# A change to a kernel

A Trainium2 kernel in raw Bass. Each change is traced through the code before it is run; then its result is given, and at the end why.

## The inputs

From the reference program:

~~~python
kernel_name = 'mk_seq_preln_d1_jaxref_r8_c82277'
_drawn_inputs = setup_inputs
def setup_inputs(seed: int=0):
    np.random.seed(seed)
    _w = jnp.asarray
    def _L0_attn_setup():
        import jax, jax.numpy as jnp
        import numpy as np
        D_ATT_IN = 128
        NUM_HEADS = 16
        D_Q = 64
        D_V = 64
        D_MODEL = 128
        def _trunc_normal(key, shape, std):
            return jax.random.truncated_normal(key, -3.0, 3.0, shape, dtype=jnp.float32) * std
        key = jax.random.key(seed)
        k_x, k_q, k_k, k_v, k_o = jax.random.split(key, 5)
        def init_w(k, out_f, in_f):
            s = np.sqrt(2.0 / (in_f + out_f))
            return _trunc_normal(k, (out_f, in_f), s)
        return {'in_features': jax.random.normal(k_x, (4, 256, D_ATT_IN), dtype=jnp.float32), 'w_q': init_w(k_q, NUM_HEADS * D_Q, D_ATT_IN), 'w_k': init_w(k_k, NUM_HEADS * D_Q, D_ATT_IN), 'w_v': init_w(k_v, NUM_HEADS * D_V, D_ATT_IN), 'w_o': init_w(k_o, D_MODEL, NUM_HEADS * D_V)}
    _L0_attn_in = _L0_attn_setup()
    def _L0_ffn_setup():
        import jax, jax.numpy as jnp
        import numpy as np
        E, K, D, H = (8, 2, 128, 256)
        B, S = (1, 128)
        def _grouped_swiglu(x_sorted, counts, w1, w2, w3):
            if hasattr(jax.lax, 'ragged_dot'):
                gs = counts.astype(jnp.int32)
                h = jax.nn.silu(jax.lax.ragged_dot(x_sorted, w1, gs)) * jax.lax.ragged_dot(x_sorted, w3, gs)
                return jax.lax.ragged_dot(h, w2, gs)
            pos = jnp.arange(x_sorted.shape[0])
            eid = jnp.searchsorted(jnp.cumsum(counts), pos, side='right')
            out = jnp.zeros((x_sorted.shape[0], w2.shape[-1]), x_sorted.dtype)
            for e in range(w1.shape[0]):
                xm = jnp.where((eid == e)[:, None], x_sorted, 0.0)
                he = jax.nn.silu(xm @ w1[e]) * (xm @ w3[e])
                out = out + he @ w2[e]
            return out
        key = jax.random.key(seed)
        k0, k1, k2, k3, k4 = jax.random.split(key, 5)
        sD = 1.0 / np.sqrt(D)
        sH = 1.0 / np.sqrt(H)
        return {'hidden_states': jax.random.normal(k0, (B, S, D), jnp.float32), 'gate_w': jax.random.normal(k1, (E, D), jnp.float32) * sD, 'w1': jax.random.normal(k2, (E, D, H), jnp.float32) * sD, 'w2': jax.random.normal(k3, (E, H, D), jnp.float32) * sH, 'w3': jax.random.normal(k4, (E, D, H), jnp.float32) * sD}
    _L0_ffn_in = _L0_ffn_setup()
    _d = {'L0_attn_in_features': _L0_attn_in['in_features'], 'L0_attn_w_q': _L0_attn_in['w_q'], 'L0_attn_w_k': _L0_attn_in['w_k'], 'L0_attn_w_v': _L0_attn_in['w_v'], 'L0_attn_w_o': _L0_attn_in['w_o'], 'L0_ffn_gate_w': _L0_ffn_in['gate_w'], 'L0_ffn_w1': _L0_ffn_in['w1'], 'L0_ffn_w2': _L0_ffn_in['w2'], 'L0_ffn_w3': _L0_ffn_in['w3']}
    _x0 = _d['L0_attn_in_features']
    _d['L0_attn_in_features'] = jax.random.normal(jax.random.fold_in(jax.random.key(seed), 1), (4, 1024, 128), dtype=_x0.dtype)
    del _x0
    return _d
def setup_inputs(seed=0):
    import zlib
    import numpy as np
    out = dict(_drawn_inputs(seed))
    spreads = {}
    factors = {}
    for name, (base, spread) in spreads.items():
        noise = np.random.default_rng([zlib.crc32(name.encode()), seed]).standard_normal(out[name].shape)
        drawn = base * np.exp(spread * noise) if base else spread * noise
        out[name] = jnp.asarray(drawn.astype(out[name].dtype))
    for name, factor in factors.items():
        out[name] = (out[name] * factor).astype(out[name].dtype)
    return out
~~~

## The kernel

This version passes the check below. Parts that the changes do not touch are left out, as marked.

~~~python
from contextlib import ExitStack
import numpy as np
import concourse.bass as bass
from concourse import mybir
P = 128
B, S, D = 4, 1024, 128
E, H, K = 8, 256, 2
F_ATT = 1024
EPS = 1e-5
N_TOK = B * S
QT = S // P
N_TILES = B * QT
HALF_QT = QT // 2
ORDER = list(range(HALF_QT))
for _b in range(B):
    for _i in range(HALF_QT):
        late = [_b * QT + HALF_QT + _i]
        early = [(_b + 1) * QT + _i] if _b + 1 < B else []
        ORDER += late + early
assert sorted(ORDER) == list(range(N_TILES))
FC = F_ATT // P
GROUPS = [(a, 4) for a in range(0, N_TILES, 4)]
MOST = max(n for _, n in GROUPS)
NG = len(GROUPS)
ROWS_RING = 16
DMAS = (4, 5)
GROUPS_OF = {a + n: gr for gr, (a, n) in enumerate(GROUPS) for n in range(GROUPS[gr][1])}
ROW = D + 4
VG = D + E
COL_DEST, COL_W = D, D + 1
STRETCH = N_TOK + P
LANES = 8
OUT_LANES = 2 * LANES
MOST_TILES = (K * N_TOK + E * (P - 1)) // P
NT = MOST_TILES
LISTED = -(-NT // LANES) * LANES
SPARE = LISTED - K * N_TOK // P
HALF = 4
ROWS_HALF = K * P * sum(n for _, n in GROUPS[:HALF + 1])
NT0 = (ROWS_HALF - E * (P - 1)) // P // LANES * LANES
NEAR = 16
FAR, LATER = 6, 63
SOWN = 3
LEVELS = (HALF, FAR, len(GROUPS) - 1, len(GROUPS) - 1)
SEG = len(LEVELS) * E
# ... lines 46 to 49 left out
N_PARTS = 5
REST_AT = [8, 9, 10, 12, 14, 16, 18]
M0 = NT0 // LANES
XS_ROWS = E * STRETCH + SPARE * P
YB_ROWS = K * N_TOK + (E + SPARE) * P
MASK = -3.0e38
IN_RANGE = "counts add up to K * N_TOK, and the expert number of a list entry is clamped to E - 1"
WIDE = H // P * D
SET = 2 * H
LIST0 = 4
RING, AHEAD = 4, 3
LEAD, LAG = 4, 3
FIN = 4
SOW_LAG = 5
STORED = (K * P * (N_TILES - SOWN) + E * (P - 1)) // P
BY_PE = NT - STORED
NF = N_TILES // FIN
ZF = 8
CHUNKS = [(0, 2), (4, 4), (6, 4), (12, 4), (14, 4), (20, 4), (22, 4), (28, 2)]
N_EARLY, N_LATER = 5, 7
FETCH_AT = [66, 67, 68, 69, 70]
N_SOON, ADD_AT = 3, [59, 61, 63]
REST_OF = (STORED // OUT_LANES, STORED % OUT_LANES)
def pieces(c):
    a, apart = CHUNKS[c]
    return [(a, FIN)] if apart == 2 and c < NF - 1 else [(a, 2), (a + apart, 2)]
assert all(sorted(ORDER[c * FIN:(c + 1) * FIN]) == [n + i for n, z in pieces(c) for i in range(z)] for c in range(NF))
XT_LEAD, TV_LEAD, S_LEAD = 3, 2, 1
STAT1_GROUP, STAT1_EARLY = 4, 12
WARM, WARM_ON = 5, 8
NORM1_LEAD, NORM1_BY_DVE = 4, 8
PV_LAG, X1_LAG, NORM2_LAG = 1, 2, 3
ROUTE_LAG, RANK_LAG, WEIGH_LAG = 2, 3, 4
def build(nc, x, w_q, w_k, w_v, w_o, gate_w, w1, w2, w3, out):
    f32, bf16, f16 = mybir.dt.float32, mybir.dt.bfloat16, mybir.dt.float16
    i32, u32 = mybir.dt.int32, mybir.dt.uint32
    ALU, ACT, AX = mybir.AluOpType, mybir.ActivationFunctionType, mybir.AxisListType
    ds = bass.ds
    xs = nc.dram_tensor("expert_rows", (XS_ROWS, ROW), f32, kind="Internal").ap()
    yb = nc.dram_tensor("choice_rows", (YB_ROWS, D), f32, kind="Internal").ap()
    ctx = ExitStack()
    with ctx:
        def sb(name, shape, dt=f32):
            return ctx.enter_context(nc.sbuf_tensor(name, shape, dt))
        def pb(name):
            return ctx.enter_context(nc.psum_tensor(name, [P, 512], f32))
        def sem(name):
            return ctx.enter_context(nc.semaphore(name))
        X = sb("X", [P, N_TILES, VG])
        W = sb("W", [P, E * SET])
# ... lines 100 to 108 left out
        before = sb("before", [P, P], f16)
# ... lines 110 to 115 left out
        XX = sb("XX", [P, N_TILES, P])
        TL = sb("TL", [P, N_TILES, P + VG])
# ... lines 118 to 122 left out
        PT = sb("PT", [P, 2, S])
        woT = PT[:, 0, 0:FC * P].rearrange("p (c q) -> p c q", c=FC)
        MT = PT[:, 1, 0:P]
# ... lines 126 to 139 left out
        NL = len(LEVELS)
# ... lines 141 to 151 left out
        padrows = sb("padrows", [P, E + SPARE, ROW])
# ... lines 153 to 155 left out
        ysb, ycol = sb("ysb", [P, OUT_LANES, D]), sb("ycol", [P, OUT_LANES, COL_W + 1 - COL_DEST])
# ... lines 157 to 159 left out
        yf = TLf[:, 0:ZF * K * FIN * D].rearrange("p (z k i d) -> p z k i d", z=ZF, k=K, i=FIN)
        assert ZF >= NF
        pS = [ctx.enter_context(nc.psum_tensor(f"scores{i}", [P, 1024], f32)) for i in range(2)]
# ... lines 163 to 178 left out
        pt_mm, pt_ev, pv_mm, rinv_rdy, x1_rdy = sem("pt_mm"), sem("pt_ev"), sem("pv_mm"), sem("rinv_rdy"), sem("x1_rdy")
# ... lines 180 to 185 left out
        listing, list_rdy, pad0_rdy, padded = sem("listing"), sem("list_rdy"), sem("pad0_rdy"), sem("padded")
        xt_in = [sem(f"xt_in{j}") for j in range(LANES)]
        y_out = [sem(f"y_out{q}") for q in range(OUT_LANES)]
        head_mm, step_mm, xT_rdy, sil_rdy, g_rdy = (
            sem("head_mm"), sem("step_mm"), sem("xT_rdy"), sem("sil_rdy"), sem("g_rdy"))
        ycol_rdy = sem("ycol_rdy")
        Wt_rdy, y_rdy = sem("Wt_rdy"), sem("y_rdy")
        y_zero, low_rdy, lowf_rdy, pick_rdy, sown_mm = (
            sem("y_zero"), sem("low_rdy"), sem("lowf_rdy"), sem("pick_rdy"), sem("sown_mm"))
        sum2, last0, last1 = sem("sum2"), sem("last0"), sem("last1")
        assert NF - N_EARLY == LAG
        yf_in = [sem(f"yf_in{j}") for j in range(ZF)]
        sum0, sum1, out_done = sem("sum0"), sem("sum1"), sem("out_done")
        N_DESTS = 2 + (NF - 2) // 2
        N_CONST, N_PADS, M_TILES = 6, 11 + K * N_DESTS, LISTED // LANES
        ov = out.rearrange("b (i p) d -> p (b i) d", p=P)
        def is_tile(u):
            return 0 <= u < N_TILES
        def blocks(u):
            return token_tile(u) % QT + 1
        def first_key(u):
            return token_tile(u) // QT * QT
        def chunks(u):
            return sum(-(-blocks(v) // 4) for v in range(u))
        def token_tile(u):
            return ORDER[u]
        def group_at(s, lag):
            return next((gr for gr, (a, n) in enumerate(GROUPS) if a + n - 1 + lag == s), None)
        def wait(eng, semaphore, count):
            if count > 0:
                eng.wait_ge(semaphore, count)
        def has_xx(s):
            return is_tile(s + XT_LEAD)
        def has_tl(s):
            return is_tile(s + TV_LEAD)
        def n_xx(s):
            return sum(has_xx(z) for z in range(-XT_LEAD, s + 1))
        def n_tl(s):
            return sum(has_tl(z) for z in range(-TV_LEAD, s + 1))
        def wide(u):
            return blocks(u) > HALF_QT
        pX = pS[1][:, 512:]
        assert not any(wide(u) and u % 2 for u in range(N_TILES - XT_LEAD))
        RANKS = pM[:, 0:(MOST + 2) * E]
        LAST_SLOT = N_TILES - 1 + LANES
        LAST_WIDE = N_TILES - HALF_QT
        assert RANK_LAG <= LANES
        assert BY_PE <= len(pick) and STORED // OUT_LANES == (NT - 1) // OUT_LANES
        LAST = NF - 1
        yv = yb[0:K * N_TOK, :].rearrange("(k c p i) d -> p k c i d", k=K, c=NF, i=FIN)
        def projected(s):
            return pT[0] if s == 1 - TV_LEAD else pM
        def weighed(u):
            return (pO if u < N_TILES - 1 else pT[1])[:, 0:VG]
        PAIR = [0, 1, 7, 0, 1, 7, 6, 0]
        LAST_TURN = NT - LEAD
        ACC = [bank[7], bank[6]]
        def sown_at(i):
            return (ACC[0], 0) if i < SOWN - 2 else (ACC[1], (i - SOWN + 2) * D)
        def pair_bank(t):
            if t < LANES:
                return PAIR[t]
            return PAIR[LANES - RING + t % RING] if t < LAST_TURN else (t - LAST_TURN) % 2
        def pair_before(t):
            return next((n for n in range(t - 1, -1, -1) if pair_bank(n) == pair_bank(t)), None)
        assert pair_bank(LAST_TURN - 1) == 6 and pair_bank(LAST_TURN - 2) == 7 and STORED >= LAST_TURN - LAG
        assert all(pair_before(t) == t - RING for t in range(LANES, LAST_TURN + 1))
        def stores_in(eng, t0, t1):
            for q in range(OUT_LANES):
                if len(range(q, t1, OUT_LANES)) > len(range(q, t0, OUT_LANES)):
                    eng.wait_ge(y_out[q], 16 * len(range(q, t1, OUT_LANES)))
        def fetch_last(eng, k):
            eng.dma_start(yf[:, LAST, k, :, :], yv[:, k, LAST, :, :]).then_inc(yf_in[LAST], 16)
        def write_last(eng, h):
            n, z = pieces(LAST)[h]
            eng.wait_ge(last1, h + 1)
            eng.dma_start(ov[:, n:n + z, :], X[:, n:n + z, 0:D]).then_inc(out_done, 16)
        block = ctx.enter_context(nc.Block())
        @block.sync
        def _(sp):
# ... lines 266 to 276 left out
                for b, j in ((0, HALF_QT + i), (1, i)):
                    sp.dma_start(Xv[:, b, j:j + H2, :], xv[:, b, j:j + H2, :]).then_inc(arrived, 16)
            sp.dma_start(Xv[:, 1, HALF_QT:, :], xv[:, 1, HALF_QT:, :]).then_inc(x_tail, 16)
            sp.dma_start(Xv[:, 2, :, :], xv[:, 2, :, :]).then_inc(x_tail, 16)
            sp.dma_start(Xv[:, 3, :, :], xv[:, 3, :, :]).then_inc(x_far, 16)
            for half, w in enumerate((w1, w3)):
                sp.dma_start(We[:, :, half * H:(half + 1) * H], w.rearrange("e p h -> p e h")).then_inc(w_in, 16)
            sp.dma_start(w2_sb[:, :].rearrange("p (e d) -> p e d", d=D),
                         w2.rearrange("e (t p) d -> p (e t) d", p=P)).then_inc(w_in, 16)
            sp.wait_ge(pads_rdy, N_PADS)
            sp.dma_start(xs[E * STRETCH:XS_ROWS, :].rearrange("(j p) c -> p j c", p=P),
                         padrows[:, E:, :]).then_inc(padded, 16)
            for k in range(K):
                sp.dma_start(yv[:, k, LAST, :, :], padrows[:, 0:FIN, 0:D]).then_inc(y_zero, 16)
            def load(m, pads=(), between=False):
                _, firsts = nc.values_load_multi_w_load_instructions(
                    row0[0:1, ds(m * LANES, LANES)], engines=[sp.engine], min_val=0, max_val=XS_ROWS - P,
                    skip_runtime_bounds_check_because=IN_RANGE)
                for j, r in enumerate(firsts):
                    if isinstance(m, int) and m * LANES + j >= NT:
                        break
                    if not isinstance(m, int) or m >= 1:
                        sp.wait_ge(ycol_rdy, m * LANES + j - LANES + 1)
                    sp.dma_start(xt[:, j, :], xs[ds(r, P), :]).then_inc(xt_in[j], 16)
                    for e in range(j, len(pads), LANES):
                        sp.dma_start(xs[ds(pads[e], P), :], padrows[:, e, :]).then_inc(padded, 16)
                    if between:
                        after_load(m * LANES + j)
            def rows_of(groups):
                for gr in groups:
                    sp.wait_ge(scattered[gr], 16 * K * GROUPS[gr][1])
            rows_of(range(HALF + 1))
            sp.wait_ge(list_rdy, 1)
            load(0)
            with sp.Fori(1, M0 - 1) as m:
                load(m)
            sp.wait_ge(pad0_rdy, 1)
            _, starts = nc.values_load_multi_w_load_instructions(
                pad0[0:1, :], engines=[sp.engine], min_val=0, max_val=XS_ROWS - P,
                skip_runtime_bounds_check_because=IN_RANGE)
            load(M0 - 1, starts)
            rows_of(range(HALF + 1, NG))
            sp.wait_ge(padded, 16 * (E + 1))
            sp.wait_ge(list_rdy, 2)
            def fetch(c):
                for k in range(K):
                    sp.dma_start(yf[:, c, k, :, :], yv[:, k, c, :, :]).then_inc(yf_in[c], 16)
            def write(c):
                sp.wait_ge(sum1, c + 1)
                for n, z in pieces(c):
                    sp.dma_start(ov[:, n:n + z, :], X[:, n:n + z, 0:D]).then_inc(out_done, 16)
            def after_load(t):
                if t == FETCH_AT[0]:
                    for q in range(OUT_LANES):
                        sp.wait_ge(y_out[q], 16 * len(range(q, NT0 + NEAR, OUT_LANES)))
                if t in FETCH_AT:
                    fetch(FETCH_AT.index(t))
# ... lines 334 to 344 left out
            write_last(sp, 0)
            sp.wait_ge(out_done, 16 * sum(len(pieces(c)) for c in range(NF)))
        @block.gpsimd
        def _(pool):
            nc.gpsimd.memset(identf[:, :], 0.0).then_inc(const0, 1)
            pool.wait_ge(const0, 1)
            nc.gpsimd.affine_select(out=identf[:, :], in_=identf[:, :], compare_op=ALU.not_equal, fill=1.0,
                                    base=0, pattern=[[-1, P]], channel_multiplier=1).then_inc(ident_rdy, 1)
            nc.gpsimd.memset(halves[:, :], -0.5).then_inc(consts, 1)
            def rstd_1(u0):
                t = slice(u0, u0 + STAT1_GROUP)
                pool.wait_ge(ve1_rdy, u0 // STAT1_GROUP + 1)
                nc.gpsimd.tensor_tensor(rstd1[:, t], ve1[:, t], halves[:, :], ALU.pow).then_inc(rstd1_rdy, 1)
            def rstd_2(u):
                pool.wait_ge(ve2_rdy, u + 1)
                nc.gpsimd.tensor_tensor(rstd2[:, u:u + 1], ve2[:, u:u + 1], halves[:, 0:1],
                                        ALU.pow).then_inc(rstd2_rdy, 1)
            def pad_constants():
                nc.gpsimd.memset(padrows[:, :, :], 0.0).then_inc(const0, 1)
                pool.wait_ge(const0, 2)
                nc.gpsimd.iota(padrows[:, :, COL_DEST].bitcast(u32), [[P, E + SPARE]], base=K * N_TOK,
                               channel_multiplier=1).then_inc(pads_rdy, 1)
            def mask_constants():
                nc.gpsimd.memset(maskb[:, :], 0.0).then_inc(const0, 1)
                nc.gpsimd.memset(onesb[:, :], 1.0).then_inc(consts, 1)
                pool.wait_ge(const0, 3)
                pool.wait_ge(consts, 2)
                nc.gpsimd.affine_select(out=maskb[:, :], in_=maskb[:, :], compare_op=ALU.is_ge, fill=MASK,
                                        base=0, pattern=[[-1, P]], channel_multiplier=1).then_inc(consts, 1)
                nc.gpsimd.tensor_copy(identb[:, :], identf[:, :]).then_inc(consts, 1)
                nc.gpsimd.affine_select(out=before[:, :], in_=onesb[:, :], compare_op=ALU.is_gt, fill=0.0,
                                        base=0, pattern=[[1, P]], channel_multiplier=-1).then_inc(consts, 1)
                nc.gpsimd.iota(counted[:, 0, 0, :], [[STRETCH // P, E]], base=0, channel_multiplier=0,
                               allow_small_or_imprecise_dtypes=True).then_inc(consts, 1)
            def routing_constants():
                for k in range(K):
                    D_ = dests[:, :, k].bitcast(u32)
                    for c in (0, NF - 1):
                        n = CHUNKS[c][0]
                        nc.gpsimd.iota(D_[:, n:n + FIN], [[1, FIN]], base=k * N_TOK + c * FIN * P,
                                       channel_multiplier=FIN).then_inc(pads_rdy, 1)
                    for c in range(1, NF - 1, 2):
                        n = CHUNKS[c][0]
                        nc.gpsimd.iota(D_[:, n:n + 2 * FIN].rearrange("p (h c j) -> p h c j", h=2, c=2),
                                       [[2, 2], [FIN * P, 2], [1, 2]], base=k * N_TOK + c * FIN * P,
                                       channel_multiplier=FIN).then_inc(pads_rdy, 1)
                nc.gpsimd.iota(iota8[:, :], [[1, E]], base=0, channel_multiplier=0,
                               allow_small_or_imprecise_dtypes=True).then_inc(pads_rdy, 1)
# ... lines 393 to 404 left out
            def scatter(gr, u, k):
                if (u, k) == (GROUPS[gr][0], 0):
                    pool.wait_ge(row_rdy, gr + 1)
                nc.gpsimd.indirect_dma_start(
                    xs, bass.IndirectOffsetOnAxis(ap=slots[:, u, k:k + 1], axis=0),
                    rows[:, u % ROWS_RING, k, :], None).then_inc(scattered[gr], 16)
            def store(r, q):
                pool.wait_ge(y_rdy, r * OUT_LANES + q + 1)
                if not isinstance(r, int):
                    pool.sem_inc(held, 1)
                    pool.wait_ge(step_mm, r * OUT_LANES + q + 2 + LAG)
                    pool.sem_inc(held, 1)
                nc.gpsimd.indirect_dma_start(
                    yb, bass.IndirectOffsetOnAxis(ap=ycol[:, q, 0:1].bitcast(u32), axis=0),
                    ysb[:, q, :], None).then_inc(y_out[q], 16)
            waiting = []
            pad_constants()
            mask_constants()
            rstd_1(0)
            routing_constants()
            for u0 in range(STAT1_GROUP, STAT1_EARLY, STAT1_GROUP):
                rstd_1(u0)
            def await_rows(gr):
                a, n = GROUPS[gr]
                waiting.extend((gr, v, k) for v in range(a, a + n) for k in range(K))
            for s in range(N_TILES):
                u = s + STAT1_EARLY
                if is_tile(u) and u % STAT1_GROUP == STAT1_GROUP - 1:
                    rstd_1(u - STAT1_GROUP + 1)
                if waiting and (not wide(s) or s >= LAST_WIDE):
                    pool.wait_ge(xx_ev, n_xx(s))
                    scatter(*waiting.pop(0))
                if is_tile(s - X1_LAG):
# ... lines 438 to 440 left out
                if waiting:
                    pool.wait_ge(pt_ev, chunks(s + 1))
                    scatter(*waiting.pop(0))
                if waiting and is_tile(s + 1) and not wide(s):
                    pool.wait_ge(p_rdy, s + 2)
                    scatter(*waiting.pop(0))
            rstd_2(N_TILES - X1_LAG)
            scatter(*waiting.pop(0))
            rstd_2(N_TILES - 1)
            def after_tile(n):
                pool.wait_ge(step_mm, 1 + DMAS[0] * n // DMAS[1])
            turn = len(waiting)
            await_rows(NG - 1)
            for n in range(turn):
                after_tile(n)
                scatter(*waiting.pop(0))
            stored = 0
            for n in range(turn, turn + len(waiting) + NT0):
                after_tile(n)
                if (n - turn) % 5 in (0, 2) and waiting:
                    scatter(*waiting.pop(0))
                elif stored < NT0:
                    if stored == 0:
                        pool.wait_ge(y_zero, 16 * K)
                    store(stored // OUT_LANES, stored % OUT_LANES)
                    stored += 1
            with pool.Fori(NT0 // OUT_LANES, REST_OF[0] - 1) as r:
                for q in range(OUT_LANES):
                    store(r, q)
            for t in range((REST_OF[0] - 1) * OUT_LANES, STORED):
                store(t // OUT_LANES, t % OUT_LANES)
        @block.tensor
        def _(pe):
            mm = nc.tensor.matmul
            def transposes(s):
                wait(pe, xx_ev, n_xx(s - 1))
                u = s + XT_LEAD
                pe.wait_ge(xn_rdy, u + 1)
                nc.tensor.transpose(pX[:, 0:P], xn[:, u % 4, :], identf[:, :]).then_inc(xx_mm, 1)
# ... lines 480 to 492 left out
            def projections(s):
                pe.wait_ge(xx_ev, n_xx(s + TV_LEAD - XT_LEAD))
                if s > 1 - TV_LEAD:
                    wait(pe, xg_rdy, n_tl(s - 1) if s > 2 - TV_LEAD else 1)
                gr = group_at(s - 1, RANK_LAG)
                if gr is not None:
                    pe.wait_ge(place_rdy, gr + 1)
                n = token_tile(s + TV_LEAD)
                b = projected(s)
                mm(b[:, 0:P], A_sb[:, :], XX[:, n, :], start=True, stop=True)
                mm(b[:, P:P + VG + E], XX[:, n, :], M_sb[:, :], start=True, stop=True).then_inc(tl_mm, 1)
            def turn(u):
                pe.wait_ge(p_rdy, u + 1)
                if u == 0:
                    pe.wait_ge(xg_rdy, n_tl(1 - TV_LEAD))
                for c in range(chunks(u + 1) - chunks(u)):
                    n = chunks(u) + c
                    wait(pe, pt_ev, n - 1)
                    for kt in range(4 * c, min(4 * c + 4, blocks(u))):
                        i = nc.tensor.transpose(pT[n % 2][:, kt % 4 * P:(kt % 4 + 1) * P],
                                                Pr[:, u % 2, kt * P:(kt + 1) * P], identf[:, :])
                    i.then_inc(pt_mm, 1)
            def ranks(gr):
# ... lines 516 to 521 left out
                R_ = RANKS[:, 0:n * E].rearrange("p (a e) -> p a e", a=n)
# ... lines 523 to 535 left out
            def weigh(u):
                pe.wait_ge(pt_ev, chunks(u + 1))
                if u < N_TILES - 1:
                    wait(pe, x1_rdy, u)
                for kt in range(blocks(u)):
                    i = mm(weighed(u), PT[:, u % 2, kt * P:(kt + 1) * P], TL[:, first_key(u) + kt, P:],
                           start=kt == 0, stop=kt == blocks(u) - 1)
                i.then_inc(pv_mm, 1)
            def sow(t):
                n = t - STORED
                pe.wait_ge(y_rdy, t + 1)
                pe.wait_ge(pick_rdy, n + 1)
                for i in range(SOWN):
                    a, at = sown_at(i)
                    o = mm(a[:, at:at + D], pick[n][:, i * P:(i + 1) * P], ysb[:, t % OUT_LANES, :],
                           start=n == 0 and at == 0, stop=n == BY_PE - 1, skip_group_check=True)
                if n == BY_PE - 1:
                    o.then_inc(sown_mm, 1)
# ... lines 554 to 588 left out
            def turn_head(h):
                for n in range(2):
                    pe.wait_ge(xt_in[2 * h + n], 16)
                    i = nc.tensor.transpose(bank[h][:, n * P:(n + 1) * P], xt[:, 2 * h + n, 0:D], identf[:, :])
                i.then_inc(head_mm, 1)
            def up(m, j):
                t = m * LANES + j
                pe.wait_ge(xT_rdy, t + 1)
                pe.wait_ge(Wt_rdy, t + 1)
                if isinstance(m, int) and t == RING - 1:
                    pe.wait_ge(x1_rdy, N_TILES)
                for c in range(2 * H // P):
                    mm(bank[2 + j % RING][:, c * P:(c + 1) * P], Wt[:, j % RING, c * P:(c + 1) * P],
                       xT[:, j % RING, :], start=True, stop=True)
            def pair(m, j, w):
# ... lines 604 to 606 left out
                if static and used is None:
                    pe.wait_ge(*((xT_rdy, 2 * t + 2) if t < 2 else (x1_rdy, N_TILES - 1) if b is pO else (place_rdy, NG)))
                elif static and used < LAG:
                    pe.wait_ge(xT_rdy, used + LEAD + 1)
                else:
                    pe.wait_ge(y_rdy, used - LAG + 1)
                if not static or t < LAST_TURN:
                    n = (j + LEAD) % LANES
                    pe.wait_ge(xt_in[n], 16 * (m + (j + LEAD) // LANES + 1))
                    i = nc.tensor.transpose(b[:, 0:P], xt[:, n, 0:D], identf[:, :])
                if not static or t >= LAG:
                    pe.wait_ge(g_rdy, t - LAG + 1)
                    for c in range(H // P):
                        i = mm(b[:, P:P + D], g[:, (j - LAG) % RING, c * P:(c + 1) * P], w2_sb[:, ds(w + c * D, D)],
                               start=c == 0, stop=c == H // P - 1)
                i.then_inc(step_mm, 1)
            def weights_of(m):
                _, w = nc.values_load_multi_w_load_instructions(
                    wcol[0:1, ds(m * LANES, LIST0 + LANES)], engines=[pe.engine], min_val=0,
                    max_val=(E - 1) * WIDE, skip_runtime_bounds_check_because=IN_RANGE)
                return w
# ... lines 628 to 685 left out
        def _(act):
            copy = nc.scalar.activation
            act.dma_start(gw_sb[:, :], gate_w).then_inc(gw_in, 16)
            def out_xx(s):
                act.wait_ge(xx_mm, n_xx(s))
                copy(XX[:, token_tile(s + XT_LEAD), :], pX[:, 0:P], ACT.Copy).then_inc(xx_ev, 1)
            def norm1(u):
                act.wait_ge(nmr1_rdy, (u - NORM1_BY_DVE) // STAT1_GROUP + 1)
                wait(act, xx_mm, n_xx(u - 4 - XT_LEAD) if u >= 4 else 0)
                copy(xn[:, u % 4, :], X[:, token_tile(u), 0:D], ACT.Identity, bias=nmr1[:, u:u + 1],
                     scale=rstd1[:, u:u + 1]).then_inc(xn_rdy, 1)
            def out_tl(s):
                u = s + TV_LEAD
                act.wait_ge(tl_mm, n_tl(s))
                copy(TL[:, token_tile(u), :], projected(s)[:, 0:P + VG], ACT.Copy).then_inc(tl_ev, 1)
                act.wait_ge(sd1_rdy, u // STAT1_GROUP + 1)
                copy(X[:, token_tile(u), D:], projected(s)[:, P + VG:P + VG + E], ACT.Copy, scale=sd1[:, u:u + 1]).then_inc(xg_rdy, 1)
            def out_pt(u):
                for c in range(chunks(u + 1) - chunks(u)):
                    n = chunks(u) + c
                    w = (min(4 * c + 4, blocks(u)) - 4 * c) * P
                    act.wait_ge(pt_mm, n + 1)
                    copy(PT[:, u % 2, 4 * c * P:4 * c * P + w], pT[n % 2][:, 0:w], ACT.Copy).then_inc(pt_ev, 1)
            def exps(u):
                w = blocks(u) * P
                act.wait_ge(max_rdy, u + 1)
                copy(Pr[:, u % 2, 0:w], pS[u % 2][:, 0:w], ACT.Exp, bias=negmax[:, u:u + 1], scale=1.0,
                     accum_out=rowsum[:, u:u + 1]).then_inc(p_rdy, 1)
            def weights_of(m, n):
                _, w = nc.values_load_multi_w_load_instructions(
                    wcol[0:1, ds(m * LANES + AHEAD + LIST0, n)], engines=[act.engine], min_val=0,
                    max_val=(E - 1) * WIDE, skip_runtime_bounds_check_because=IN_RANGE)
                return w
            def stage(m, j, w):
                copy(Wt[:, j % RING, :], W[:, ds(w * (SET // WIDE), SET)], ACT.Copy).then_inc(Wt_rdy, 1)
            def silu(m, j):
                act.wait_ge(step_mm, m * LANES + j + 1)
                copy(sil[:, j % RING, :], bank[2 + j % RING][:, 0:H], ACT.Silu).then_inc(sil_rdy, 1)
            def exp_logits(gr):
                a, n = GROUPS[gr]
                act.wait_ge(dlog_rdy, gr + 1)
                copy(elog[:, a:a + n, :], dlog[:, a:a + n, :], ACT.Exp).then_inc(elog_rdy, 1)
# ... lines 728 to 789 left out
        def _(dve):
            v = nc.vector
            def stats1(u):
                v.bn_stats(bn1[:, u, :], X[:, token_tile(u), 0:D]).then_inc(bn1_rdy, 1)
            def aggregate1(u):
                dve.wait_ge(bn1_rdy, u + 1)
                v.bn_aggr(mv1[:, u, :], bn1[:, u, :]).then_inc(mv1_rdy, 1)
            def variance1(u0):
                t = slice(u0, u0 + STAT1_GROUP)
                dve.wait_ge(mv1_rdy, u0 + STAT1_GROUP)
                v.tensor_scalar(ve1[:, t], mv1[:, t, 1], EPS, None, ALU.add).then_inc(ve1_rdy, 1)
            def norm1(u):
                dve.wait_ge(rstd1_rdy, u // STAT1_GROUP + 1)
                wait(dve, xx_mm, n_xx(u - 4 - XT_LEAD) if u >= 4 else 0)
                v.tensor_scalar(xn[:, u % 4, :], X[:, token_tile(u), 0:D], mv1[:, u, 0:1], rstd1[:, u:u + 1],
                                ALU.subtract, ALU.mult).then_inc(xn_rdy, 1)
            def shift1(u0):
                t = slice(u0, u0 + STAT1_GROUP)
                dve.wait_ge(rstd1_rdy, u0 // STAT1_GROUP + 1)
                v.scalar_tensor_tensor(out=nmr1[:, t], in0=mv1[:, t, 0], scalar=-1.0, in1=rstd1[:, t], op0=ALU.mult,
                                       op1=ALU.mult).then_inc(nmr1_rdy, 1)
            def spread1(u0):
                t = slice(u0, u0 + STAT1_GROUP)
                dve.wait_ge(rstd1_rdy, u0 // STAT1_GROUP + 1)
                v.tensor_tensor(sd1[:, t], ve1[:, t], rstd1[:, t], ALU.mult).then_inc(sd1_rdy, 1)
            def maximum(u):
                dve.wait_ge(s_mm, u + 1)
                v.tensor_reduce(negmax[:, u:u + 1], pS[u % 2][:, 0:blocks(u) * P], AX.X, ALU.max,
                                negate=True).then_inc(max_rdy, 1)
            def inverses(u):
                dve.wait_ge(p_rdy, u + 2)
                v.reciprocal(rinv[:, u:u + 2], rowsum[:, u:u + 2]).then_inc(rinv_rdy, 1)
            def attend(u):
                dve.wait_ge(rinv_rdy, u // 2 + 1)
                dve.wait_ge(pv_mm, u + 1)
                dve.wait_ge(xg_rdy, u + 1)
                v.scalar_tensor_tensor(out=X[:, token_tile(u), :], in0=weighed(u), scalar=rinv[:, u:u + 1],
                                       in1=X[:, token_tile(u), :], op0=ALU.mult, op1=ALU.add).then_inc(x1_rdy, 1)
            def stats2(u):
                dve.wait_ge(x1_rdy, u + 1)
                v.bn_stats(bn2[:, u, :], X[:, token_tile(u), 0:D]).then_inc(bn2_rdy, 1)
            def aggregate2(u):
                dve.wait_ge(bn2_rdy, u + 1)
                v.bn_aggr(mv2[:, u, :], bn2[:, u, :]).then_inc(mv2_rdy, 1)
            def variance2(u):
                dve.wait_ge(mv2_rdy, u + 1)
                v.tensor_scalar(ve2[:, u:u + 1], mv2[:, u, 1:2], EPS, None, ALU.add).then_inc(ve2_rdy, 1)
            def norm2(u):
                dve.wait_ge(rstd2_rdy, u + 1)
                gr = GROUPS_OF.get(u - ROWS_RING)
                if gr is not None and u - ROWS_RING == GROUPS[gr][0]:
                    dve.wait_ge(scattered[gr], 16 * K * GROUPS[gr][1])
                v.tensor_scalar(rows[:, u % ROWS_RING, :, 0:D],
                                X[:, token_tile(u):token_tile(u) + 1, 0:D].to_broadcast([P, K, D]),
                                mv2[:, u, 0:1], rstd2[:, u:u + 1], ALU.subtract, ALU.mult).then_inc(x2_rdy, 1)
            def top_values(u):
                dve.wait_ge(x1_rdy, u + 1)
                v.max(top[:, u, :], X[:, token_tile(u), D:]).then_inc(top_rdy, 1)
            def top_experts(u):
                dve.wait_ge(top_rdy, u + 1)
                v.max_index(topi[:, u, :], top[:, u, :], X[:, token_tile(u), D:]).then_inc(topi_rdy, 1)
            def route(gr):
# ... lines 852 to 859 left out
                dve.wait_ge(hot_rdy, gr + 1)
                v.tensor_tensor(counted[:, gr, 1:1 + n, :], hot[:, t, 0, :], hot[:, t, 1, :], ALU.add).then_inc(chosen_rdy, 1)
                wait(dve, seen_rdy, gr)
                dve.wait_ge(chosen_rdy, gr + 1)
                with nc.allow_low_precision("whole numbers of at most 295, exact in float16"):
                    v.tensor_reduce(counted[:, gr + 1, 0, :], counted[:, gr, 0:1 + n, :].rearrange("p a e -> p e a"), AX.X,
                                    ALU.add).then_inc(seen_rdy, 1)
            def spread(gr):
                a, n = GROUPS[gr]
                t = slice(a, a + n)
                dve.wait_ge(rstd2_rdy, a + n)
                dve.wait_ge(dtop_rdy, gr + 1)
                v.tensor_tensor(dlog[:, t, :], dtop[:, t, :], rstd2[:, t].unsqueeze(2).to_broadcast([P, n, 8]),
                                ALU.mult).then_inc(dlog_rdy, 1)
            def places(gr):
                a, n = GROUPS[gr]
                dve.wait_ge(rank_mm, gr + 1)
                if gr in LEVELS:
                    link(v.tensor_tensor(cnt[:, NL - 1 if gr == NG - 1 else LEVELS.index(gr), :],
                                         RANKS[0:1, n * E:(n + 1) * E], stretch0[0:1, :], ALU.subtract))
                if gr == NG - 1:
                    link(v.tensor_tensor(cnt[:, NL - 2, :], RANKS[0:1, (n + 1) * E:(n + 2) * E], stretch0[0:1, :],
                                         ALU.subtract))
                v.tensor_tensor(picked[:, gr % 2, 0:n, :, :], hot[:, a:a + n, :, :],
                                RANKS[:, 0:n * E].rearrange("p (a e) -> p a e", a=n).unsqueeze(2).to_broadcast([P, n, K, E]),
                                ALU.mult).then_inc(place_rdy, 1)
            def place_rows(gr):
                a, n = GROUPS[gr]
                t = slice(a, a + n)
                r = slice(a % ROWS_RING, a % ROWS_RING + n)
                for h in range(2):
                    n0, n1 = token_tile(a + h), token_tile(a + h + 2)
                    v.tensor_copy(rows[:, r.start + h:r.stop:2, :, COL_DEST].bitcast(u32),
                                  dests[:, n0:n1 + 1:n1 - n0, :].bitcast(u32))
                dve.wait_ge(place_rdy, gr + 1)
                with nc.allow_low_precision("row numbers, exact in float32"):
                    v.tensor_reduce(slots[:, t, :], picked[:, gr % 2, 0:n, :, :], AX.X, ALU.add)
            def weigh_rows(gr):
                a, n = GROUPS[gr]
                t = slice(a, a + n)
                r = slice(a % ROWS_RING, a % ROWS_RING + n)
                dve.wait_ge(elog_rdy, gr + 1)
                v.tensor_reduce(esum[:, t], elog[:, t, :], AX.X, ALU.add).then_inc(esum_rdy, 1)
                dve.wait_ge(esum_rdy, gr + 1)
                v.reciprocal(einv[:, t], esum[:, t]).then_inc(einv_rdy, 1)
                dve.wait_ge(einv_rdy, gr + 1)
                v.tensor_tensor(rows[:, r, :, COL_W], elog[:, t, 0:K], einv[:, t].unsqueeze(2).to_broadcast([P, n, K]),
                                ALU.mult).then_inc(row_rdy, 1)
            n_link = [0]
            def link(i):
                n_link[0] += 1
                i.then_inc(listing, 1)
                dve.wait_ge(listing, n_link[0])
            def whole_tiles(l, above):
                link(v.tensor_scalar(cnti[:, 0:l + 1, :], cnt[:, 0:l + 1, :], float(above), None, ALU.add))
                link(v.tensor_scalar(ntiles[:, 0:l + 1, :], cnti[:, 0:l + 1, :], P.bit_length() - 1, None,
                                     ALU.logical_shift_right))
                link(v.tensor_copy(ntf[:, 0:l + 1, :], ntiles[:, 0:l + 1, :]))
            def passed(n, segments):
                m = len(segments)
                past_ = past[:, 0:n * m].rearrange("p (t e) -> p t e", e=m)
                v.tensor_tensor(past_, cum[:, 1:m + 1].unsqueeze(1).to_broadcast([1, n, m]),
                                iotat[:, 0:n].unsqueeze(2).to_broadcast([1, n, m]), ALU.is_le)
            def jumps(n, segments, first):
                m = len(segments)
                past_ = past[:, 0:n * m].rearrange("p (t e) -> p t e", e=m)
                pasts_ = pasts[:, 0:n * m].rearrange("p (t e) -> p t e", e=m)
                link(v.tensor_tensor(jump[:, 0:m], first[:, 1:m + 1], first[:, 0:m], ALU.subtract))
                link(v.tensor_tensor(step[:, 0:m], jump[:, 0:m], new[:, 0:m], ALU.subtract))
                link(v.tensor_tensor(pasts_, past_, step[:, 0:m].unsqueeze(1).to_broadcast([1, n, m]), ALU.mult))
            def experts_of(t, segments):
                n, m = t.stop - t.start, len(segments)
                v.tensor_reduce(e_of[:, t], past[:, 0:n * m].rearrange("p (t e) -> p t e", e=m), AX.X, ALU.add)
            def jumped(t, segments):
                n, m = t.stop - t.start, len(segments)
                link(v.tensor_reduce(s_of[:, t], pasts[:, 0:n * m].rearrange("p (t e) -> p t e", e=m), AX.X, ALU.add))
            def places_of(t, first):
                n = t.stop - t.start
                v.tensor_scalar(wcol[:, LIST0 + t.start:LIST0 + t.stop], e_of[:, t], float(E - 1), float(WIDE),
                                ALU.min, ALU.mult)
                link(v.scalar_tensor_tensor(out=i_of[:, t], in0=s_of[:, t], scalar=first[:, 0:1],
                                            in1=iotat[:, 0:n], op0=ALU.add, op1=ALU.add))
                link(v.tensor_scalar(r_of[:, t], i_of[:, t], float(P), None, ALU.mult))
                v.scalar_tensor_tensor(out=row0[:, t], in0=e_of[:, t], scalar=float(STRETCH), in1=r_of[:, t],
                                       op0=ALU.mult, op1=ALU.add).then_inc(list_rdy, 1)
            def list_full(part):
                t, experts = slice(0, NT0), range(E)
# ... lines 947 to 961 left out
            def list_rest(part):
                t, segments = slice(NT0, LISTED), range(SEG)
                if part == 0:
                    v.tensor_tensor(pad0[:, :], cnt[:, NL - 1, :], stretch0[0:1, :], ALU.add).then_inc(pad0_rdy, 1)
                    whole_tiles(NL - 1, P - 1)
                elif part == 1:
# ... lines 968 to 985 left out
            def out_head(h):
                dve.wait_ge(head_mm, h + 1)
                v.tensor_copy(xT[:, 2 * h:2 * h + 2, :],
                              bank[h][:, 0:2 * P].rearrange("p (n c) -> p n c", n=2)).then_inc(xT_rdy, 2)
            def keep_places(r, q):
                if not isinstance(r, int) or r >= 1:
                    dve.wait_ge(y_out[q], 16 * r)
                v.tensor_copy(ycol[:, q, :], xt[:, q % LANES, COL_DEST:COL_W + 1]).then_inc(ycol_rdy, 1)
            def out_pair(r, q):
                t = r * OUT_LANES + q
                b = bank[pair_bank(t if isinstance(r, int) else OUT_LANES + q % RING)]
                dve.wait_ge(step_mm, t + 1)
                if not isinstance(r, int) or t < LAST_TURN:
                    v.tensor_copy(xT[:, (q + LEAD) % RING, :], b[:, 0:P]).then_inc(xT_rdy, 1)
                    keep_places(r + (q + LEAD) // OUT_LANES, (q + LEAD) % OUT_LANES)
                if not isinstance(r, int) or t >= LAG:
                    n = (q - LAG) % OUT_LANES
                    v.tensor_scalar(ysb[:, n, :], b[:, P:P + D], ycol[:, n, 1:2], None, ALU.mult).then_inc(y_rdy, 1)
            def gated(m, j):
                dve.wait_ge(sil_rdy, m * LANES + j + 1)
                v.tensor_tensor(g[:, j % RING, :], sil[:, j % RING, :], bank[2 + j % RING][:, H:2 * H],
                                ALU.mult).then_inc(g_rdy, 1)
            def low_places():
                q = STORED % OUT_LANES
                dve.wait_ge(ycol_rdy, NT)
                v.tensor_scalar(lowi[:, :], ycol[:, q:q + BY_PE, 0].bitcast(u32), N_TOK - 1, None,
                                ALU.bitwise_and).then_inc(low_rdy, 1)
                dve.wait_ge(low_rdy, 1)
                v.tensor_copy(lowf[:, :], lowi[:, :]).then_inc(lowf_rdy, 1)
            def picks(t):
                n = t - STORED
                dve.wait_ge(lowf_rdy, 1)
                v.tensor_scalar(pick[n], place_of_tok[:, :, :].rearrange("p i q -> p (i q)"), lowf[:, n:n + 1], None,
                                ALU.is_equal).then_inc(pick_rdy, 1)
            def tile_step(r, q):
                def of(q):
                    return r * (OUT_LANES // LANES) + q // LANES, q % LANES
                out_pair(r, q)
                gated(*of(q))
            def statistics(u0):
                for u in range(u0, u0 + STAT1_GROUP):
                    stats1(u)
                for u in range(u0, u0 + STAT1_GROUP):
                    aggregate1(u)
                variance1(u0)
            dve.wait_ge(gw_in, 16)
            v.tensor_reduce(gsum[:, :], gw_sb[:, :], AX.X, ALU.add).then_inc(gsum_rdy, 1)
            dve.wait_ge(gsum_rdy, 1)
            v.tensor_scalar(gmean[:, :], gsum[:, :], 1.0 / D, None, ALU.mult).then_inc(gmean_rdy, 1)
            dve.wait_ge(gmean_rdy, 1)
            v.tensor_scalar(gwc[:, :], gw_sb[:, :], gmean[:, 0:1], None, ALU.subtract).then_inc(gwc_rdy, 1)
            dve.wait_ge(gwT_mm, 1)
            v.tensor_copy(M_sb[:, VG:], pO[:, 0:E]).then_inc(gwT_rdy, 1)
# ... lines 1039 to 1108 left out
            def end_of(u):
                if u % 2 == 0:
                    inverses(u)
                attend(u)
                stats2(u)
                aggregate2(u)
                variance2(u)
# ... lines 1116 to 1129 left out
            norm2(u - 1)
            tile_step(0, 1)
            norm2(u)
            spread(gr)
            tile_step(0, 2)
            places(gr)
            place_rows(gr)
            tile_step(0, 3)
            weigh_rows(gr)
            for j in range(4, LANES):
                tile_step(0, j)
            pairs = X[:, :, 0:D].rearrange("p (n t) d -> p n t d", t=2)
            def add_choice(c, k):
                a, apart = CHUNKS[c]
                Xc = pairs[:, a // 2:a // 2 + apart // 2 + 1:apart // 2, :, :]
                if k == 0:
                    dve.wait_ge(yf_in[c], 16 * K)
                else:
                    dve.wait_ge(sum0, c + 1)
                v.tensor_tensor(Xc, Xc, yf[:, c, k, :, :].rearrange("p (n t) d -> p n t d", t=2),
                                ALU.add).then_inc([sum0, sum1][k], 1)
            for t in range(LANES, OUT_LANES + LAG):
                tile_step(0, t)
                if t in REST_AT:
                    list_rest(REST_AT.index(t))
            with dve.Fori(1, (NT0 + NEAR) // OUT_LANES) as r:
                for q in range(LAG, OUT_LANES + LAG):
                    tile_step(r, q)
            for t in range(NT0 + NEAR + LAG, NT):
                tile_step(t // OUT_LANES, t % OUT_LANES)
                for k in range(K):
                    if t - k in ADD_AT:
                        add_choice(ADD_AT.index(t - k), k)
                if t == NT - LEAD - 1:
                    low_places()
                for n in range(2):
                    if STORED <= STORED + 2 * (t - NT + LEAD) + n < NT:
                        picks(STORED + 2 * (t - NT + LEAD) + n)
            out_pair(*divmod(NT, OUT_LANES))
            add_choice(N_SOON, 0)
            out_pair(*divmod(NT + 1, OUT_LANES))
            add_choice(N_SOON, 1)
            out_pair(*divmod(NT + 2, OUT_LANES))
            for c in range(N_SOON + 1, LAST):
                for k in range(K):
                    add_choice(c, k)
            n1 = N_TILES - SOWN
            dve.wait_ge(sown_mm, 1)
            for i in range(SOWN - 2):
                v.tensor_tensor(X[:, n1 + i, 0:D], X[:, n1 + i, 0:D], ACC[0][:, i * D:(i + 1) * D],
                                ALU.add).then_inc(sum2, 1)
            v.tensor_tensor(X[:, N_TILES - 2:, 0:D], X[:, N_TILES - 2:, 0:D],
                            ACC[1][:, 0:2 * D].rearrange("p (n d) -> p n d", d=D), ALU.add).then_inc(sum2, 1)
            dve.wait_ge(yf_in[LAST], 16 * K)
            for h, (n, z) in enumerate(pieces(LAST)):
                at = n - CHUNKS[LAST][0]
                dve.wait_ge(sum2, min(SOWN - 2, 1) if h == 0 else SOWN - 1)
                v.tensor_tensor(X[:, n:n + z, 0:D], X[:, n:n + z, 0:D], yf[:, LAST, 0, at:at + z, :],
                                ALU.add).then_inc(last0, 1)
                dve.wait_ge(last0, h + 1)
                v.tensor_tensor(X[:, n:n + z, 0:D], X[:, n:n + z, 0:D], yf[:, LAST, 1, at:at + z, :],
                                ALU.add).then_inc(last1, 1)
_INS = ["L0_attn_in_features", "L0_attn_w_q", "L0_attn_w_k", "L0_attn_w_v", "L0_attn_w_o",
        "L0_ffn_gate_w", "L0_ffn_w1", "L0_ffn_w2", "L0_ffn_w3"]
_OUT = (B, S, D)
def kernel(**inputs):
# ... lines 1196 to 1199 left out
    for name in _INS:
        a = np.ascontiguousarray(inputs[name])
        arrays[name] = a
        args.append(nc.dram_tensor(name, a.shape, mybir.dt.from_np(a.dtype), kind="ExternalInput").ap())
    out = nc.dram_tensor("out", _OUT, mybir.dt.float32, kind="ExternalOutput").ap()
# ... lines 1205 to 1208 left out
~~~

## The check

Each version is built for the chip and then run in the instruction-level simulator with its race detector on. The run must end, and the outputs must be finite and agree with the reference within bounds. A version can fail by a data race, a semaphore race, a deadlock, NaN or inf, wrong values, a read of memory that it has not written, or a refusal by the build. The simulator fills memory that was never written with NaN and refuses most reads of bytes that still belong to an earlier tile.

## Change 1, to the kernel above

~~~diff
--- before.py
+++ after.py
@@ -68,7 +68,7 @@
 CHUNKS = [(0, 2), (4, 4), (6, 4), (12, 4), (14, 4), (20, 4), (22, 4), (28, 2)]
 N_EARLY, N_LATER = 5, 7
 FETCH_AT = [66, 67, 68, 69, 70]
-N_SOON, ADD_AT = 3, [59, 61, 63]
+N_SOON, ADD_AT = 5, [59, 61, 63, 65, 67]
 REST_OF = (STORED // OUT_LANES, STORED % OUT_LANES)
 def pieces(c):
     a, apart = CHUNKS[c]
@@ -195,10 +195,13 @@
         sum2, last0, last1 = sem("sum2"), sem("last0"), sem("last1")
         assert NF - N_EARLY == LAG
         yf_in = [sem(f"yf_in{j}") for j in range(ZF)]
-        sum0, sum1, out_done = sem("sum0"), sem("sum1"), sem("out_done")
+        y_base, sum1, out_done = sem("y_base"), sem("sum1"), sem("out_done")
         N_DESTS = 2 + (NF - 2) // 2
         N_CONST, N_PADS, M_TILES = 6, 11 + K * N_DESTS, LISTED // LANES
         ov = out.rearrange("b (i p) d -> p (b i) d", p=P)
+        ZERO_ROWS = (E + SPARE) * P
+        ZERO_AT = range(N_TOK, YB_ROWS, ZERO_ROWS)
+        assert (YB_ROWS - N_TOK) % ZERO_ROWS == 0
         def is_tile(u):
             return 0 <= u < N_TILES
         def blocks(u):
@@ -288,6 +291,16 @@
                          padrows[:, E:, :]).then_inc(padded, 16)
             for k in range(K):
                 sp.dma_start(yv[:, k, LAST, :, :], padrows[:, 0:FIN, 0:D]).then_inc(y_zero, 16)
+            for n in ZERO_AT:
+                sp.dma_start(yb[n:n + ZERO_ROWS, :].rearrange("(j p) d -> p j d", p=P),
+                             padrows[:, :, 0:D]).then_inc(y_zero, 16)
+            def lay_residual(c):
+                sp.wait_ge(x1_rdy, (c + 1) * FIN)
+                for n, z in pieces(c):
+                    i = 0 if n == CHUNKS[c][0] else 2
+                    sp.dma_start(yv[:, 0, c, i:i + z, :], X[:, n:n + z, 0:D]).then_inc(y_base, 16)
+            for c in range(HALF + 1):
+                lay_residual(c)
             def load(m, pads=(), between=False):
                 _, firsts = nc.values_load_multi_w_load_instructions(
                     row0[0:1, ds(m * LANES, LANES)], engines=[sp.engine], min_val=0, max_val=XS_ROWS - P,
@@ -308,6 +321,8 @@
             rows_of(range(HALF + 1))
             sp.wait_ge(list_rdy, 1)
             load(0)
+            for c in range(HALF + 1, LAST):
+                lay_residual(c)
             with sp.Fori(1, M0 - 1) as m:
                 load(m)
             sp.wait_ge(pad0_rdy, 1)
@@ -416,7 +431,7 @@
                     pool.sem_inc(held, 1)
                 nc.gpsimd.indirect_dma_start(
                     yb, bass.IndirectOffsetOnAxis(ap=ycol[:, q, 0:1].bitcast(u32), axis=0),
-                    ysb[:, q, :], None).then_inc(y_out[q], 16)
+                    ysb[:, q, :], None, compute_op=ALU.add).then_inc(y_out[q], 16)
             waiting = []
             pad_constants()
             mask_constants()
@@ -461,7 +476,8 @@
                     scatter(*waiting.pop(0))
                 elif stored < NT0:
                     if stored == 0:
-                        pool.wait_ge(y_zero, 16 * K)
+                        pool.wait_ge(y_zero, 16 * (K + len(ZERO_AT)))
+                        pool.wait_ge(y_base, 16 * sum(len(pieces(c)) for c in range(LAST)))
                     store(stored // OUT_LANES, stored % OUT_LANES)
                     stored += 1
             with pool.Fori(NT0 // OUT_LANES, REST_OF[0] - 1) as r:
@@ -1139,15 +1155,12 @@
             for j in range(4, LANES):
                 tile_step(0, j)
             pairs = X[:, :, 0:D].rearrange("p (n t) d -> p n t d", t=2)
-            def add_choice(c, k):
+            def add_choices(c):
                 a, apart = CHUNKS[c]
                 Xc = pairs[:, a // 2:a // 2 + apart // 2 + 1:apart // 2, :, :]
-                if k == 0:
-                    dve.wait_ge(yf_in[c], 16 * K)
-                else:
-                    dve.wait_ge(sum0, c + 1)
-                v.tensor_tensor(Xc, Xc, yf[:, c, k, :, :].rearrange("p (n t) d -> p n t d", t=2),
-                                ALU.add).then_inc([sum0, sum1][k], 1)
+                dve.wait_ge(yf_in[c], 16 * K)
+                y0, y1 = (yf[:, c, k, :, :].rearrange("p (n t) d -> p n t d", t=2) for k in range(K))
+                v.tensor_tensor(Xc, y0, y1, ALU.add).then_inc(sum1, 1)
             for t in range(LANES, OUT_LANES + LAG):
                 tile_step(0, t)
                 if t in REST_AT:
@@ -1157,22 +1170,17 @@
                     tile_step(r, q)
             for t in range(NT0 + NEAR + LAG, NT):
                 tile_step(t // OUT_LANES, t % OUT_LANES)
-                for k in range(K):
-                    if t - k in ADD_AT:
-                        add_choice(ADD_AT.index(t - k), k)
+                if t in ADD_AT:
+                    add_choices(ADD_AT.index(t))
                 if t == NT - LEAD - 1:
                     low_places()
                 for n in range(2):
                     if STORED <= STORED + 2 * (t - NT + LEAD) + n < NT:
                         picks(STORED + 2 * (t - NT + LEAD) + n)
-            out_pair(*divmod(NT, OUT_LANES))
-            add_choice(N_SOON, 0)
-            out_pair(*divmod(NT + 1, OUT_LANES))
-            add_choice(N_SOON, 1)
-            out_pair(*divmod(NT + 2, OUT_LANES))
-            for c in range(N_SOON + 1, LAST):
-                for k in range(K):
-                    add_choice(c, k)
+            for t in range(NT, NT + LAG):
+                out_pair(*divmod(t, OUT_LANES))
+            for c in range(N_SOON, LAST):
+                add_choices(c)
             n1 = N_TILES - SOWN
             dve.wait_ge(sown_mm, 1)
             for i in range(SOWN - 2):
~~~

### Trace

1. The hunks, in order.
 - `N_SOON` becomes 5 and `ADD_AT` gains 65 and 67.
 - Semaphore `sum0` is dropped and `y_base` added. `ZERO_ROWS`, `ZERO_AT` and an assert are added.
 - SP gains zero DMAs into DRAM `yb` (on `y_zero`), plus `lay_residual`, which copies `X` into `yv[:, 0, c]` (on `y_base`), five chunks before `load(0)`.
 - SP calls `lay_residual` for the remaining chunks below `LAST` after `load(0)`.
 - Pool's `store` gets `compute_op=ALU.add`.
 - Pool's first store waits for larger counts.
 - DVE's `add_choices` does `X = y0 + y1` in one add.
 - The DVE tail loop calls it at five places, then for `range(N_SOON, LAST)`.

2. Constants. `MOST_TILES` = (8192 + 1016) // 128 = 71, so NT = 71, LISTED = 72 and SPARE = 8. `YB_ROWS` = 8192 + 16·128 = 10240. `ZERO_ROWS` = 2048, so `ZERO_AT` = 4096, 6144, 8192, and 6144 % 2048 = 0 satisfies the assert. `ROWS_HALF` = 5120 and NT0 = 32. STORED = 8440 // 128 = 65, BY_PE = 6, LAST_TURN = 67.

3. Zero DMA shapes. `padrows` is `[P, E + SPARE, ROW]` = [128, 16, 132]. The source `padrows[:, :, 0:D]` is [128, 16, 128], and the destination `"(j p) d -> p j d"` over 2048 rows has the same shape. Columns 0:D come from the memset to 0.0; the iota touches only column `COL_DEST` = 128. SP has waited `pads_rdy` for `N_PADS`. Source and shape are sound.

4. Which `yb` rows does each SP write cover? `yv` maps (k, c, p, i) to row k·4096 + c·512 + 4p + i.
 - The retained loop `sp.dma_start(yv[:, k, LAST, :, :], padrows[:, 0:FIN, 0:D])` covers rows 3584–4095 for k = 0 and 7680–8191 for k = 1.
 - The added loop covers 4096–6143, 6144–8191 and 8192–10239.
 - `lay_residual(c)` for c = 0..6 covers 0–3583.
 Every row gets a base value, but rows 7680–8191 are written twice: by the retained k = 1 DMA and by the added DMA at n = 6144.

5. Does anything order those two writes? Both are issued by SP. Between them stand only the n = 4096 DMA's issue and loop text; no `wait_ge` appears. Both increment `y_zero`, which is waited for only by Pool, later. The Trainium skill's DMA page says that two DMAs through one engine are not ordered, that within a queue a later descriptor's completion does not show that an earlier one has finished writing, and that nothing orders DMAs across the sixteen engines. Both DMAs spread over many engines with different row splits. This is a write-write overlap in DRAM without order. Both write zeros, so values would survive, but a race detector judges accesses, not values.

6. `lay_residual` data. `x1_rdy` rises once per `attend(u)`, and chunk c holds `ORDER[4c:4c+4]`, so the wait for 4(c + 1) covers its four tiles. Chunk 1 = (4, 4) has pieces (4, 2) and (8, 2), placed at i = 0 and i = 2. The iota for `dests` with pattern `[[2, 2], [FIN * P, 2], [1, 2]]` gives tiles 4, 5 offsets 0, 1 and tiles 8, 9 offsets 2, 3 of chunk 1. Chunk 0 has one piece of four. The residual lands where choice 0 of the same token lands.

7. Pool's waits. `y_zero` receives 2 + 3 = 5 DMAs, and `16 * (K + len(ZERO_AT))` = 80. `y_base` receives one piece for chunk 0 and two for each of chunks 1..6, 13 in all, and the wait asks 16·13 = 208. Both are full totals, so no partial count can satisfy them.

8. The accumulating store. It is issued from Pool, which the skill allows for accumulate, with f32 on both sides. Repeated rows in one DMA would lose additions, but token destinations are distinct by (k, token) and pad destinations come from the iota over 8192 upward. Each listed row is handled once as far as the printed lines show; `list_full` and `list_rest` are partly left out. Every target row is based before store 0.

9. Does `add_choices` overwrite `X` while `lay_residual` still reads it? The chain is: `y_base` full, Pool's wait, stores, `y_out`, SP's wait at `FETCH_AT[0]`, `fetch`, `yf_in[c]`, DVE's `dve.wait_ge(yf_in[c], 16 * K)`. The `X` read is complete before the overwrite. The arithmetic is residual + choice 0 plus choice 1, equal to the former sum. The last chunk keeps `X` outside `yb`: its k = 0 and k = 1 rows start at zero and are added to `X` as before.

10. Can the earlier DVE waits stall? At t = 67 DVE awaits chunk 4, fetched at load 70, which needs `ycol_rdy` ≥ 63. `out_pair` at t = 59 already made 64 places available. Chunk 0 at t = 59 needs load 66, which asks 59. The fetch also awaits stores below 48, whose `y_rdy` values come from earlier DVE steps. Trips at 61, 63 and 65 have more margin. The loop runs t = 51..70, so all five places are met. `sum1` rises in chunk order 0..6, matching `write(c)`'s `c + 1`; removing `sum0` removes only the wait between the two former adds.

11. Can SP stall in `lay_residual`? The first five need `x1_rdy` = 20, while the following `rows_of(range(HALF + 1))` already needed those tiles' rows. Chunks 5 and 6 need 28, after `load(0)`. The printed attention functions wait on nothing from later loads. Part of the DVE and PE schedule is left out, but no printed line closes a cycle.

12. New operands. `add_choices` reads two `yf` views in SBUF over all partitions and writes `X`: legal on DVE. No tensor grows. SP's lines between `after_load` and `write_last` are left out; the printed ones use `sum1` and `fetch` unchanged.

13. Weighing. The accumulation, residual placement, counts and waits close. What remains is step 5: rows 7680–8191 of `choice_rows` are zeroed by two DMAs in flight together with no semaphore between them. It is met on every run, before any store, and would be reported as a data race unless same-queue DMAs are counted as ordered, which the skill denies. The forecast is a data race, with a pass as the alternative.

Verdict before the run: it fails with a data race (chance of passing: 32 in 100).

### Result

The version failed with a data race.

~~~text
RaceCondition: Single-core race (core 0)
WRITE(choice_rows) without proper synchronization with prior op WRITE(choice_rows) that updates y_zero to 32, but this WRITE only waited on y_zero >= 0. Both are SDMA packets (numbered per (queue, engine) ring, over the whole run, in the order their producers registered them): prior is packets on HWDGE queue of SP (qSPDynamicHW) engines 0,1,2,3,4,5,6,7,8,9,10,11,12,13,14,15 (#19 on engine 0); current is packets on HWDGE queue of SP (qSPDynamicHW) engines 0,1,2,3,4,5,6,7,8,9,10,11,12,13,14,15 (#21 on engine 0): the two DMAs spray these bytes over their engines differently (or the simulator does [cut]
Prior Instruction I-72 :  SP DMACopy out=[dt.float32@choice_rows_set+983040:[[128, 512], [1, 1], [1, 128]]] in=[dt.float32@padrows_set:[[2112, 128], [132, 4], [1, 128]]] queue=qSPDynamicHW mode=Copy oob_is_err=True cce_op=AluOpType.bypass single_packet=False ant_dge_precooked=False  update:S[y_zero]+=16
Current Instruction I-74 :  SP DMACopy out=[dt.float32@choice_rows_set+786432:[[128, 128], [16384, 16], [1, 128]]] in=[dt.float32@padrows_set:[[2112, 128], [132, 16], [1, 128]]] queue=qSPDynamicHW mode=Copy oob_is_err=True cce_op=AluOpType.bypass single_packet=False ant_dge_precooked=True  update:S[y_zero]+=16
~~~

## Trying a fix

Step 5 found this fault: I-72 starts at element 983040, row 7680, and I-74 at 786432, row 6144; neither waits. The message is cut. Only the retained k = 1 write is redundant, so dropping it, and its share of Pool's `y_zero` count, leaves every row zeroed once.

~~~diff
--- before.py
+++ after.py
@@ -290,6 +290,5 @@
             sp.dma_start(xs[E * STRETCH:XS_ROWS, :].rearrange("(j p) c -> p j c", p=P),
                          padrows[:, E:, :]).then_inc(padded, 16)
-            for k in range(K):
-                sp.dma_start(yv[:, k, LAST, :, :], padrows[:, 0:FIN, 0:D]).then_inc(y_zero, 16)
+            sp.dma_start(yv[:, 0, LAST, :, :], padrows[:, 0:FIN, 0:D]).then_inc(y_zero, 16)
             for n in ZERO_AT:
                 sp.dma_start(yb[n:n + ZERO_ROWS, :].rearrange("(j p) d -> p j d", p=P),
@@ -477,5 +476,5 @@
                 elif stored < NT0:
                     if stored == 0:
-                        pool.wait_ge(y_zero, 16 * (K + len(ZERO_AT)))
+                        pool.wait_ge(y_zero, 16 * (1 + len(ZERO_AT)))
                         pool.wait_ge(y_base, 16 * sum(len(pieces(c)) for c in range(LAST)))
                     store(stored // OUT_LANES, stored % OUT_LANES)
~~~

The base writes now cover rows 3584 to 4095, the three blocks from 4096 to 10239, and the residual rows 0 to 3583, with no overlap. Four DMAs raise `y_zero` to 64, exactly what Pool awaits, so a partial count cannot pass. The remaining risk is a fault hidden so far in the accumulating stores, in repeated target rows, or in a left-out line that uses `y_zero`. The printed waits order the rest, so a pass is more likely. Chance of passing: 82 in 100.

The patched version passed the check.

The pass confirms that the overlap was the fault and that 64 on `y_zero` suffices; it was not run on a chip. The patch cures the fault and gives up only the duplicate zeroing. "leaves every row zeroed once" is too wide: rows 0 to 3583 get no zeros but the residual. No run tested the hunk with the lowered count alone.

## Why change 1 failed

The rule is the Trainium skill's DMA page: within one queue of one DMA engine a later write comes after an earlier read but is not ordered after an earlier write, and nothing orders DMAs across engines. To order two writes of the same bytes, let the second DMA's issue wait for the first one's completion semaphore. Before the change the retained loop was the only printed writer of those rows ahead of the stores, and Pool's `y_zero` wait held the stores back.

On a chip either order leaves zeros, since both copy memset columns of `padrows`, and Pool waits for the full 80 before the first accumulating store. Only the checker objects (not run on a chip).

The trace in hindsight. The forecast was right, and steps 4 and 5, which decide the case, hold. Recounted for the failing version: 10240 rows, 80 for `y_zero`, 13 pieces and 208 for `y_base` all hold. In step 10, `m * LANES + j - LANES + 1` gives 59 at load 66 and 63 at load 70, and with LEAD = 4 `out_pair` at t = 59 keeps place 63, which brings `ycol_rdy` to 64, as the step says. Step 8 rested on partly left-out `list_full` and `list_rest`, steps 11 and 12 on unseen schedule lines. The result settles that the check does not count these two same-queue DMAs as ordered, and the pass of the patched version removes the doubts on accumulation and deadlock, in the simulator only.

To carry over. When DMAs are added to initialise a DRAM buffer, compute the row range of each against the initialising DMAs kept beside them: an overlap of two DMAs issued by SP without a semaphore wait is a race even if both write the same zeros from one queue.
